# A change to a kernel

A Trainium2 kernel in raw Bass. Each change is traced through the code before it is run; then its result is given, and at the end why.

## The inputs

From the reference program:

~~~python
kernel_name = 'mk_hybrid_d1_jaxref_r8_1a0f43'
~~~

The reference program's inputs, by name, type and shape:

~~~text
L0_attn_a_x: float32 [2, 1024, 256]
L0_attn_a_Wq: float32 [256, 256]
L0_attn_a_Wk: float32 [256, 256]
L0_attn_a_Wv: float32 [256, 256]
L0_attn_a_Wo: float32 [256, 256]
L0_attn_b_attn_norm_w: float32 [256]
L0_attn_b_Wq: float32 [256, 256]
L0_attn_b_Wk: float32 [256, 256]
L0_attn_b_Wv: float32 [256, 256]
L0_attn_b_conv_q: float32 [256, 4]
L0_attn_b_conv_k: float32 [256, 4]
L0_attn_b_conv_v: float32 [256, 4]
L0_attn_b_Wbeta: float32 [32, 256]
L0_attn_b_out_norm_w: float32 [256]
L0_attn_b_Wout: float32 [256, 256]
L0_attn_b_mlp_norm_w: float32 [256]
L0_attn_b_Wgate: float32 [704, 256]
L0_attn_b_Wup: float32 [704, 256]
L0_attn_b_Wdown: float32 [256, 704]
L0_ffn_w_up_q: int32 [1024, 256]
L0_ffn_w_up_scale: float32 [1024, 4]
L0_ffn_b_up: float32 [1024]
L0_ffn_w_up_lora_a: float32 [256, 16]
L0_ffn_w_up_lora_b: float32 [16, 1024]
L0_ffn_w_down_q: int32 [256, 1024]
L0_ffn_w_down_scale: float32 [256, 16]
L0_ffn_b_down: float32 [256]
L0_ffn_w_down_lora_a: float32 [1024, 16]
L0_ffn_w_down_lora_b: float32 [16, 256]
~~~

## The kernel

This version passes the check below. Parts that the changes do not touch are left out, as marked.

~~~python
import concourse.bass as bass
from concourse import mybir
from contextlib import ExitStack
F32 = mybir.dt.float32
BF16 = mybir.dt.bfloat16
I32 = mybir.dt.int32
ACT = mybir.ActivationFunctionType
ALU = mybir.AluOpType
AX = mybir.AxisListType
B, T, D = 2, 1024, 256
H, DK = 32, 8
W = 128
NB = T // W
BT = B * W
KT = D // 128
HH = D // 128
HPH = H // HH
FF = 1024
FT = FF // 128
RANK = 16
QBLK = 64
INTER = 704
IT = (INTER + 127) // 128
TAPS = 4
C = 4
NC_ = W // C
VH = 2
VR = DK // VH
# ... lines 29 to 36 left out
LOG_EXP_SET = "natural_log_exp_and_others"
LN_EPS, RMS_EPS, L2_MIN2 = 1e-5, 1e-6, 1e-24
HALF = FT // 2
SUB = 32
# ... lines 41 to 46 left out
def layer_program(nc, a):
    with ExitStack() as ctx:
        def sb(name, shape, dt=F32):
            return ctx.enter_context(nc.sbuf_tensor(name, shape, dt))
        def sem(name):
            return ctx.enter_context(nc.semaphore(name))
        q_pieces = nc.dram_tensor("q_pieces", (NB, 3, HH, 128, B, W), BF16, kind="Internal").ap()
        k_pieces = nc.dram_tensor("k_pieces", (3, HH, 128, B, W + T), BF16, kind="Internal").ap()
# ... lines 55 to 58 left out
        ident = sb("ident", [128, 128])
        ones = sb("ones", [128, 128])
        head_sum = sb("head_sum", [128, 128])
        to_lanes = sb("to_lanes", [128, B * HH, 128])
        edge_mask_f = sb("edge_mask_f", [128, 2 * SUB])
        tri_mask_f = sb("tri_mask_f", [128, 2 * W])
        identb = sb("identb", [128, 128], BF16)
        edge_mask = sb("edge_mask", [128, 2 * SUB], BF16)
        tri_mask = sb("tri_mask", [128, 2 * W], BF16)
        stack_cols = sb("stack_cols", [128, 2])
        eps = sb("eps", [128, 6])
        wqkv_a = sb("wqkv_a", [128, KT, 3 * D])
        wo_a = sb("wo_a", [128, KT, D])
        wqkv_b = sb("wqkv_b", [128, KT, 3 * D])
        wbeta = sb("wbeta", [128, KT, B, 128])
        wout_b = sb("wout_b", [128, KT, D])
        wgu = sb("wgu", [128, KT, 2 * INTER])
        wdown_b = sb("wdown_b", [128, IT, D])
        norm_w = sb("norm_w", [128, 3, KT])
        conv_w = sb("conv_w", [128, 3, HH, TAPS])
        w_up = sb("w_up", [128, KT, FF])
        w_dn = sb("w_dn", [128, FT, D])
# ... lines 81 to 85 left out
        tok_c = sb("tok_c", [128, B, D])
        feat_c = sb("feat_c", [128, KT, B, W])
# ... lines 88 to 91 left out
        sq = sb("sq", [128, D])
# ... lines 93 to 100 left out
        x2 = sb("x2", [128, B, D])
        z = sb("z", [128, B, D])
        x2_c = sb("x2_c", [128, B, D])
        z_c = sb("z_c", [128, B, D])
        hid = sb("hid", [128, FT, BT])
        hid_c = sb("hid_c", [128, HALF, BT])
        sqk = sb("sqk", [128, 2, HH * BT])
        conv = sb("conv", [128, 3, HH * BT])
        pieces = conv[:].bitcast(BF16).rearrange("p s (a t) -> p (s a) t", a=2).rearrange("p (s j) t -> p s j t", s=2)
        rest = sqk
        x_next = x2
        tok_next = sqk[:, 0].rearrange("p (b d) -> p b d", b=B)
        q_stack = sb("q_stack", [128, 2, HPH, W], BF16)
        k_stack = sb("k_stack", [128, 2, HPH, 2 * W], BF16)
        v_ext = sb("v_ext", [128, B, 2, H, VE])
# ... lines 116 to 128 left out
        tm = sb("tm", [128, NC_, C, C])
        mm_ = sb("mm_", [128, C, C, NC_])
        tmp_t = sb("tmp_t", [128, NC_, C])
        k_til = sb("k_til", [128, NC_, C, DK])
        tmp_k = prodk.rearrange("p h b q c -> p (h b q c)")[:, 0:NC_ * C * DK].rearrange("p (c i k) -> p c i k", i=C, k=DK)
        lane_buf = sb("lane_buf", [128, NC_ * VR * C * (DK + 1)])
        first = lane_buf[:].rearrange("p (c v i k) -> p c v i k", v=VR, i=C, k=DK + 1)
        tmp_v = sb("tmp_v", [128, NC_, VR, C])
        u_l = sb("u_l", [128, NC_, VR, C])
        pair_l = u_l[:].rearrange("p c v i -> p (c v i)").rearrange("p (a c) -> p a c", c=NC_)
        state = sb("state", [128, NC_ + 1, VR, DK, C + 1])
        out_terms = lane_buf[:, 0:VR * W // 2 * (DK + C)].rearrange("p (v c i e) -> p v c i e", v=VR, i=C, e=DK + C)
        o_l = k_l[:].rearrange("p k t -> p (k t)")[:, 0:VR * W].rearrange("p (v c i) -> p v c i", v=VR, i=C)
        o_t = q_l[:, 0:DK // 2].rearrange("p k t -> p (k t)").rearrange("p (h b t) -> p h b t", h=HH, b=B)
        o_n = q_l[:, DK // 2:DK].rearrange("p k t -> p (k t)").rearrange("p (h b t) -> p h b t", h=HH, b=B)
        gate = probs[:, 0].rearrange("p (i t) -> p i t", i=2)
# ... lines 145 to 153 stand in the diff
        consts_cast = sem("consts_cast")
        weights_scaled = sem("weights_scaled")
        zeroed = sem("zeroed")
        pad_out = sem("pad_out")
        x_loaded = sem("x_loaded")
        x_used = sem("x_used")
        vstep = sem("vstep")
        astep = sem("astep")
        gstep = sem("gstep")
# ... lines 163 to 173 left out
        qkv_done = sem("qkv_done")
        piece1 = sem("piece1")
        rest1 = sem("rest1")
        piece2 = sem("piece2")
        piece3 = sem("piece3")
        v_done = sem("v_done")
# ... lines 180 to 182 left out
        stack_init = sem("stack_init")
# ... lines 184 to 251 left out
        out_stored = sem("out_stored")
        inner = [(i, min(128, INTER - 128 * i)) for i in range(IT)]
        N_UNITS = B * H // 2
        STACK_DMAS = 2 * len(PIECE_PAIRS) + 1
# ... lines 256 to 262 stand in the diff
            (conv_w[:], a["conv_w"]),
            (wqkv_b[:], a["wqkv_b"].rearrange("(k p) n -> p k n", p=128)),
            (wbeta[:], a["wbeta"].rearrange("(k p) b n -> p k b n", p=128)),
            (norm_w[:], a["norm_w"]),
# ... lines 267 to 281 stand in the diff
        def terms_of(engine, cs, steps=range(C)):
            qc = q_l[:].rearrange("p k (c i) -> p i c k", i=C)
            n_c = cs.stop - cs.start
            for i in steps:
                for v in range(VR):
                    engine.tensor_tensor(out_terms[:, v, :, i, 0:DK], state[:, cs, v, :, C], qc[:, i, cs, :], ALU.mult)
                last = engine.tensor_tensor(
                    out_terms[:, :, :, i, DK:DK + C],
                    mm_[:, i, :, cs].rearrange("p j (o c) -> p o c j", o=1).broadcast_to([128, VR, n_c, C]),
                    u_l[:, cs].rearrange("p c v j -> p v c j"), ALU.mult)
# ... lines 292 to 323 stand in the diff
                sp.dma_start(x_next[:], x_v[bass.ds(n, 1)].rearrange("n p b d -> (n p) b d")).then_inc(x_loaded, 16)
            def load_residual(n):
                sp.wait_ge(x_used, n + 1)
                sp.dma_start(x_in[:], x_v[bass.ds(n, 1)].rearrange("n p b d -> (n p) b d")).then_inc(x_again, 16)
            def load_stacks(n, g):
                b, hh = divmod(g, HH)
                sp.dma_start(q_stack[MROW:MROW + 3, g % 2], a["zero_rows"]).then_inc(stacks_in[g % 2], 16)
                for r, (i, j) in enumerate(PIECE_PAIRS):
                    rows = slice(r * DK, (r + 1) * DK)
                    sp.dma_start(q_stack[rows, g % 2], q_pieces[bass.ds(n, 1), i, hh, :, b, :].rearrange(
                        "n (h d) t -> d (n h) t", d=DK)).then_inc(stacks_in[g % 2], 16)
                    sp.dma_start(k_stack[rows, g % 2], k_pieces[j, hh, :, b, bass.ds(n * W, 2 * W)].rearrange(
                        "(h d) t -> d h t", d=DK)).then_inc(stacks_in[g % 2], 16)
            def load_pad(n):
                for ring in range(2):
                    sp.dma_start(k_stack[PADROW:PADROW + 1, ring],
                                 a["pad_row"][:, n * W:(n + 2) * W].rearrange("a (o t) -> a o t", o=1)
                                 .broadcast_to([1, HPH, 2 * W])).then_inc(pad_in, 16)
            def pieces_to_dram(n):
                sp.wait_ge(piece3, n * 2 + 2)
                for p in range(3):
# ... lines 345 to 347 left out
                    for hh in range(HH):
                        sp.dma_start(k_pieces[p, hh, :, :, bass.ds(n * W + W, W)],
                                     pieces[:, 1, p, hh * BT:(hh + 1) * BT].rearrange("p (b t) -> p b t", b=B)
                                     ).then_inc(pieces_out, 16)
            def load_max(n, g):
                sp.wait_ge(m_copied, n * NG + g + 1)
                for j in range(3):
                    sp.dma_start(q_stack[MROW + j:MROW + j + 1, g % 2], m_rows[j * HPH:(j + 1) * HPH, g % 2, :]
# ... lines 356 to 364 left out
            def to_lanes_dma(n, after_c):
                sp.wait_ge(unit_ready, n * 2 + 2)
                sp.wait_ge(silu_ready, n * 3 + 3)
                for s, dst in enumerate((lane_q, lane_k, lane_v)):
                    for hh in range(HH):
                        sp.dma_start(dst[:, hh].rearrange("b p t -> p b t"),
# ... lines 371 to 375 left out
                for src, dst in ((lane_q, q_l), (lane_k, k_l)):
                    sp.dma_start(dst[:].rearrange("p k t -> p (k t)"),
                                 src.rearrange("b hh (h o d) t -> (b hh h) o (d t)", o=1, d=DK)
                                 .broadcast_to([B * H, VH, DK * W])).then_inc(lanes_in, 16)
                sp.dma_start(v_l[:].rearrange("p k t -> p (k t)"),
                             lane_v.rearrange("b hh (h v) t -> (b hh h) (v t)", v=VR)).then_inc(lanes_in, 16)
            def body(t, scan=True, following=True, front=True):
# ... lines 383 to 403 left out
                    load_residual(t + 2)
                if following:
                    to_lanes_dma(n, scan)
                if scan:
# ... lines 408 to 417 stand in the diff
            body(-1, scan=False)
            with sp.Fori(0, NB - 2) as t:
                body(t)
            body(NB - 2, front=False)
            body(NB - 1, following=False, front=False)
            sp.wait_ge(out_stored, 16 * NB + 16)
        @block.gpsimd
        def _(pool):
            pool.memset(q_stack[:], 0.0).then_inc(zeroed, 1)
            pool.memset(v_ext[:], 0.0).then_inc(gstep, 1)
            pool.wait_ge(gstep, 1)
            pool.memset(v_ext[:, :, :, :, DK:DK + 1], 1.0).then_inc(zeroed, 1)
            pool.memset(raw[:], 0.0).then_inc(zeroed, 1)
# ... lines 431 to 437 stand in the diff
                nonlocal steps
                steps += 1
                ins.then_inc(gstep, 1)
                pool.wait_ge(gstep, steps)
            def first_terms(n):
                pool.wait_ge(scanned, n + 1)
                terms_of(pool, slice(0, NC_ // 2)).then_inc(terms_ready, 1)
            def ffn_bias(n):
                pool.wait_ge(x1_ready, n + 1)
                pool.wait_ge(tok_ready, n * 3 + 2)
                for b in range(B):
                    last = pool.tensor_tensor(x1[:, b], x1[:, b], b_dn[:], ALU.add)
                last.then_inc(x1b_ready, 1)
            def residual(n):
                pool.wait_ge(y_ready, n + 1)
                pool.tensor_tensor(x2_c[:], x2_c[:], z_c[:], ALU.add).then_inc(xy_ready, 1)
            def ffn_bias_c(n):
                pool.wait_ge(tok_c_ready, n * 2 + 2)
                for b in range(B):
                    last = pool.tensor_tensor(z_c[:, b], z_c[:, b], b_dn[:], ALU.add)
                last.then_inc(x3b_ready, 1)
            def til(n):
# ... lines 460 to 462 left out
                for j in range(C):
                    for i in range(j, C):
                        dst = first[:, :, :, i, DK] if j == 0 else tmp_v[:, :, :, i]
                        last = pool.tensor_tensor(dst, tm[:, :, i, j:j + 1].broadcast_to([128, NC_, VR]),
                                                  vc[:, :, :, j], ALU.mult)
                    if j:
                        done(last)
                        last = pool.tensor_tensor(first[:, :, :, j:C, DK], first[:, :, :, j:C, DK],
                                                  tmp_v[:, :, :, j:C], ALU.add)
                    done(last)
                pool.nop().then_inc(til_ready, 1)
            def body(t, scan=True, following=True):
# ... lines 475 to 485 left out
                pool.sem_clear(gstep)
            body(-1, scan=False)
            with pool.Fori(0, NB - 2) as t:
                body(t)
            body(NB - 2)
# ... lines 491 to 500 stand in the diff
                steps += 1
                ins.then_inc(astep, 1)
                act.wait_ge(astep, steps)
            def rsqrt(dst, src, tmp, e, scale):
                done(act.activation(tmp, src, ACT.Ln, bias=eps[:, e:e + 1], scale=scale))
                return act.activation(dst, tmp, ACT.Exp, scale=-0.5)
# ... lines 507 to 521 left out
            def hold(n):
                act.wait_ge(z_ready, n + 1)
                act.wait_ge(out_stored, n * 16 + 16)
# ... lines 525 to 532 left out
            def piece_second(n):
                for s in range(2):
                    act.wait_ge(rest1, n * 2 + s + 1)
                    act.copy(pieces[:, s, 1], rest[:, s]).then_inc(piece2, 1)
            def values_out(n):
                act.wait_ge(qkv_done, n * 3 + 3)
                for b in range(B):
                    last = act.copy(v_ext[:, b, 1, :, 0:DK],
                                    bank[2][:, b * D:(b + 1) * D].rearrange("p (h d) -> p h d", d=DK))
                last.then_inc(v_done, 1)
# ... lines 543 to 581 left out
            def ffn(n, lo, hi):
                for i in range(lo, hi):
                    act.wait_ge(hid_done, n * FT + i + 1)
                    act.activation(hid[:, i, :], bank[1 + i % 2][:, 0:BT], ACT.Relu,
                                   bias=b_up[:, i:i + 1]).then_inc(hid_ready, 1)
            def norms_z(n):
# ... lines 588 to 591 left out
                rsqrt(rstd[:], lnv[:], lnt[:], 1, 1.0 / D).then_inc(sq_rstd, 1)
# ... lines 593 to 601 left out
            def silu_twice(n, s):
# ... lines 603 to 605 left out
                if s < 2:
                    act.wait_ge(silu_ready, n * 3 + s + 1)
                    act.activation(sqk[:, s], conv[:, s], ACT.Square).then_inc(sq_ready, 1)
            def l2_norms(n):
                for s in range(2):
# ... lines 611 to 613 left out
                    act.activation(sqk[:, s], sqk[:, s], ACT.Exp, scale=-0.5).then_inc(rn_ready, 1)
# ... lines 615 to 620 left out
            def output_rstd(n):
                act.wait_ge(oss_done, n + 1)
                rsqrt(rs_o[:], bank[6][:, 0:BT], rs_o[:], 1, 1.0 / D).then_inc(ors_ready, 1)
            def y_norm(n):
# ... lines 625 to 627 left out
                rsqrt(rstd_c[:], lnv_c[:], lnt_c[:], 1, 1.0 / D).then_inc(rstd_c_ready, 1)
            def gate_of(n, i):
                m = inner[i][1]
                act.wait_ge(gu_done, n * IT + i + 1)
                if i >= 2:
                    act.wait_ge(act_ready, n * IT + i - 1)
# ... lines 634 to 637 left out
            def ffn_c(n, lo, hi):
                for i in range(lo, hi):
                    act.wait_ge(hid_c_done, n * FT + i + 1)
# ... lines 641 to 644 left out
            def body(t, scan=True, following=True, front=True):
# ... lines 646 to 656 left out
                if following:
                    ffn(n, 2, FT)
# ... lines 659 to 682 left out
                if scan:
                    for i in range(2, IT):
                        gate_of(t, i)
                nc.scalar.preload_act_table_set(LOG_EXP_SET)
# ... lines 687 to 689 left out
                    norm_c(t)
                if following:
                    pairs_out(n)
                if scan:
# ... lines 694 to 708 stand in the diff
                body(t)
            body(NB - 2, front=False)
            body(NB - 1, following=False, front=False)
        AHEAD = 4
# ... lines 713 to 715 left out
        AHEAD = 4
        MAX_AT = [16 + k // PER for k in range(2 * UPG)] + [69 + k // PER for k in range(2 * UPG)]
        PIECES_AT = [(0, 18), (1, 20), (2, 71), (3, 73)]
        OUT_AT, NEXT_AT = (50, 68), (90, 98)
# ... lines 720 to 757 stand in the diff
                steps += 1
                ins.then_inc(vstep, 1)
                return steps
            def done(ins):
                dve.wait_ge(vstep, mark(ins))
            def flat(x):
                return x[:].rearrange("p b d -> p (b d)")
            def variance(src, st, m_v, ready):
                for b in range(B):
                    last = dve.bn_stats(st[:, b], src[:, b])
                done(last)
# ... lines 769 to 771 left out
            def subtract_scale(src, dst, m_v, rs, rs_sem, rs_count):
                dve.wait_ge(rs_sem, rs_count)
                for b in range(B):
                    last = dve.tensor_scalar(dst[:, b], src[:, b], m_v[:, b, 0:1], rs[:, b:b + 1],
                                             ALU.subtract, ALU.mult)
                return last
            def normalise(src, dst, st, m_v, rs, ready, rs_sem, rs_count):
                variance(src, st, m_v, ready)
                return subtract_scale(src, dst, m_v, rs, rs_sem, rs_count)
# ... lines 781 to 785 left out
            def rests_first(n):
                for s in range(2):
                    dve.wait_ge(piece1, n * 2 + s + 1)
                    dve.tensor_tensor(rest[:, s], bank[6 + s][:], pieces[:, s, 0], ALU.subtract).then_inc(rest1, 1)
# ... lines 790 to 799 left out
            def max_piece(n, g, step, before):
                nm = nmx[:, g]
                if step == 0:
                    dve.wait_ge(max_done, n * N_UNITS + (g + 1) * UPG)
                    return mark(dve.tensor_scalar(nm, mx[:, g], -1.0, None, ALU.mult))
                dve.wait_ge(vstep, before)
# ... lines 806 to 813 left out
            def out_scale(n, g):
# ... lines 815 to 818 left out
                dve.tensor_tensor(
                    tok[:, b, hh * 128:(hh + 1) * 128].rearrange("p (h d) -> p h d", d=DK), ov[:, :, 0:DK],
                    rden[:].rearrange("p (h o) -> p h o", o=1).broadcast_to([128, HPH, DK]),
                    ALU.mult).then_inc(o_scaled, 1)
            def first_residual(n):
# ... lines 824 to 826 left out
                dve.nop().then_inc(x1_ready, 1)
                normalise(x1, tok, stats, mv, rstd, vars_ready, rstd_ready, n * 2 + 1).then_inc(tok_ready, 1)
            def second_residual(n, after_c):
# ... lines 830 to 834 left out
                dve.nop().then_inc(x_used, 1)
# ... lines 836 to 843 left out
            def convolve(n, s, front):
# ... lines 845 to 847 left out
                for tap in range(TAPS):
                    for hh in range(HH):
                        src = raw[:, s, hh, :, tap:tap + W]
                        dst = conv[:, s, hh * BT:(hh + 1) * BT].rearrange("p (b t) -> p b t", b=B)
# ... lines 852 to 867 left out
            def units(n):
                for s in range(2):
                    dve.wait_ge(rn_ready, n * 2 + s + 1)
                    dve.tensor_tensor(conv[:, s], conv[:, s], sqk[:, s], ALU.mult).then_inc(unit_ready, 1)
# ... lines 872 to 897 left out
            def inverse_rows(n):
# ... lines 899 to 908 left out
                dve.nop().then_inc(tm_ready, 1)
# ... lines 910 to 939 left out
            def scan(n, lo, hi, following, front):
# ... lines 941 to 944 left out
                for c in range(lo, hi):
# ... lines 946 to 951 left out
                    dve.wait_ge(vstep, at)
# ... lines 953 to 955 left out
                    dve.wait_ge(vstep, at)
# ... lines 957 to 962 left out
                    dve.wait_ge(vstep, at)
# ... lines 964 to 966 left out
                    dve.wait_ge(vstep, at)
                    if (c + 1) * (DK + 1) >= NC_ // 2 * (DK + C) > c * (DK + 1):
                        dve.nop().then_inc(scanned, 1)
# ... lines 970 to 986 left out
            def y_of(n):
                dve.wait_ge(wout_done, n + 1)
                dve.wait_ge(held, n + 1)
                dve.tensor_tensor(flat(z_c), bank[6][:], flat(z_c), ALU.add).then_inc(y_ready, 1)
# ... lines 991 to 996 left out
            def act_of(n, i):
                m = inner[i][1]
                dve.wait_ge(gate_ready, n * IT + i + 1)
                if i == HALF:
                    dve.wait_ge(mlp_half, n + 1)
                dve.tensor_tensor(hid_c[0:m, i % HALF], bank[6 + i % 2][0:m, BT:2 * BT], gate[0:m, i % 2],
                                  ALU.mult).then_inc(act_ready, 1)
# ... lines 1004 to 1018 left out
            def body(t, has_scan=True, following=True, front=True):
# ... lines 1020 to 1032 left out
                if following:
                    out_scale(n, 3)
                    dve.wait_ge(o_scaled, n * 4 + 4)
                    dve.nop().then_inc(tok_ready, 1)
# ... lines 1037 to 1074 left out
                if has_scan:
                    for i in range(HALF, IT):
# ... lines 1077 to 1086 left out
                    inverse_head(n)
                    inverse_rows(n)
                    til_keys(n)
                    scan(n, 0, AHEAD, False, False)
# ... lines 1091 to 1100 stand in the diff
                body(t)
            body(NB - 2, front=False)
# ... lines 1103 to 1121 stand in the diff
                for k in range(KT):
                    for b in range(B):
                        at = (k * B + b) * W
                        last = pe.transpose(dst_bank[:, at:at + W], src[:, b, k * 128:(k + 1) * 128], ident[:])
# ... lines 1126 to 1136 left out
            def to_tokens(dst, src, w, tiles):
                for b in range(B):
                    for k, m in tiles:
                        last = pe.matmul(dst[:, b * D:(b + 1) * D], src[0:m, k, b * W:(b + 1) * W],
                                         w[0:m, k, :], start=(k == 0), stop=(k == tiles[-1][0]))
                return last
            def to_tokens_c(w, tiles, final):
                for b in range(B):
                    for k, m in tiles:
                        last = pe.matmul(bank[4 + b][:, 0:D], hid_c[0:m, k % HALF, b * W:(b + 1) * W],
                                         w[0:m, k, :], start=(k == 0), stop=(k == final))
                return last
            def queries_keys(n, s):
                if s == 0:
                    pe.wait_ge(feat_next, n + 1)
                for hh in range(HH):
                    for k in range(KT):
                        last = pe.matmul(bank[6 + s][:, hh * BT:(hh + 1) * BT],
                                         wqkv_a[:, k, s * D + hh * 128:s * D + (hh + 1) * 128],
                                         fc[:, k], start=(k == 0), stop=(k == KT - 1))
                last.then_inc(qkv_done, 1)
            def values_in(n, b):
                for k in range(KT):
                    last = pe.matmul(bank[2][:, b * D:(b + 1) * D], feat_c[:, k, b, :],
                                     wqkv_a[:, k, 2 * D:3 * D], start=(k == 0), stop=(k == KT - 1))
                if b == B - 1:
                    last.then_inc(qkv_done, 1)
            def scores_max(n, g, lo, hi):
                if lo == 0:
                    pe.wait_ge(stacks_in[g % 2], (n * (NG // 2) + g // 2 + 1) * 16 * STACK_DMAS)
                for v in range(lo, hi):
# ... lines 1168 to 1172 left out
                    for e in range(2):
                        pe.matmul(edges[:, :, e * W:e * W + SUB], identb[:],
                                  edge_mask[:, e * SUB:(e + 1) * SUB].rearrange("p (o s) -> p o s", o=1)
                                  .broadcast_to([128, 2, SUB]), start=(e == 0), stop=False, skip_group_check=True)
                    for hp in range(2):
                        for s in range(W // SUB):
                            last = pe.matmul(pb[s * SUB:(s + 1) * SUB, hp * SPAN:(hp + 1) * SPAN],
                                             q_stack[:, g % 2, 2 * v + hp, s * SUB:(s + 1) * SUB],
# ... lines 1181 to 1183 left out
            def turn_max(n, g):
# ... lines 1185 to 1189 left out
                pe.transpose(bank_b[0:5 * HPH, 0:W], mpieces[:, g].rearrange("p j h -> p (j h)"),
                             identb[:]).then_inc(m_turned, 1)
# ... lines 1192 to 1230 left out
            def attention(n, after_c, front):
                for pair in range(NG // 2):
# ... lines 1233 to 1239 left out
                    if pair == 0:
                        pe.wait_ge(v_done, n + 1)
                        if after_c:
                            pe.wait_ge(out_stored, n * 16)
# ... lines 1244 to 1265 left out
                to_tokens(bank[1], f, wo_a, [(k, 128) for k in range(KT)]).then_inc(wo_done, 1)
                if front:
                    values_in(n + 1, 1)
            def ffn_up(n, lo, hi, front):
                if lo == 0:
                    turn_a(n, 2)
                    pe.wait_ge(x1_ready, n + 1)
                    if front:
                        pe.wait_ge(v_done, n + 2)
                for i in range(lo, hi):
                    if i >= 2:
                        pe.wait_ge(hid_ready, n * FT + i - 1)
# ... lines 1278 to 1281 left out
            def ffn_down(n):
                pe.wait_ge(hid_ready, n * FT + FT)
                to_tokens(bank[3], hid, w_dn, [(k, 128) for k in range(FT)]).then_inc(ffn_done, 1)
# ... lines 1285 to 1298 left out
            def square_sums(n):
                for s in range(2):
                    pe.wait_ge(raw_ready, n * 3 + s + 1)
                    pe.wait_ge(sq_ready, n * 2 + s + 1)
                    pe.matmul(bank[1 + s][:], head_sum[:], sqk[:, s], start=True, stop=True).then_inc(ss_done, 1)
# ... lines 1304 to 1312 left out
            def output_sums(n, front):
                pe.wait_ge(osq_ready, n + 1)
                if front:
                    pe.wait_ge(rest1, n * 2 + 6)
# ... lines 1317 to 1320 left out
            def output_product(n):
                pe.wait_ge(on_ready, n + 1)
                pe.wait_ge(ors_ready, n + 1)
                to_tokens(bank[6], o_n.rearrange("p k b t -> p k (b t)"), wout_b,
                          [(k, 128) for k in range(KT)]).then_inc(wout_done, 1)
            def gate_up(n, i):
# ... lines 1327 to 1330 left out
                if i >= 2:
                    pe.wait_ge(act_ready, n * IT + i - 1)
                for g in range(2):
                    for k in range(KT):
                        last = pe.matmul(bank[6 + i % 2][0:m, g * BT:(g + 1) * BT],
                                         wgu[:, k, g * INTER + 128 * i:g * INTER + 128 * i + m],
                                         fc[:, k], start=(k == 0), stop=(k == KT - 1))
                last.then_inc(gu_done, 1)
            def mlp_down(n, half, following):
                if half == 0:
                    if following:
                        pe.wait_ge(beta_exp, n + 2)
                    pe.wait_ge(act_ready, n * IT + HALF)
                    to_tokens_c(wdown_b, inner[:HALF], IT - 1).then_inc(mlp_half, 1)
                else:
                    pe.wait_ge(act_ready, n * IT + IT)
                    to_tokens_c(wdown_b, inner[HALF:], IT - 1).then_inc(mlp_done, 1)
            def ffn_c_up(n, lo, hi):
                for i in range(lo, hi):
                    if i == 0:
                        pe.wait_ge(feat_c_ready, n * 2 + 2)
                    if i >= 2:
                        pe.wait_ge(hid_c_ready, n * FT + i - 1)
                    for k in range(KT):
                        last = pe.matmul(bank[6 + i % 2][:, 0:BT], w_up[:, k, i * 128:(i + 1) * 128],
                                         fc[:, k], start=(k == 0), stop=(k == KT - 1))
                    last.then_inc(hid_c_done, 1)
            def ffn_c_down(n, half):
                pe.wait_ge(hid_c_ready, n * FT + (half + 1) * HALF)
                to_tokens_c(w_dn, [(k, 128) for k in range(half * HALF, (half + 1) * HALF)], FT - 1
                            ).then_inc((ffn_c_half, ffn_c_done)[half], 1)
            def body(t, scan=True, following=True, front=True):
                n = t + 1
                if following:
                    attention(n, scan, front)
                    ffn_up(n, 0, HALF, front)
                    ffn_up(n, HALF, FT, front)
# ... lines 1368 to 1375 left out
                if scan:
                    turn_c(t, 1)
                    for i in range(IT):
# ... lines 1379 to 1385 left out
                    pairs(n)
                if scan:
                    turn_c(t, 2)
                    ffn_c_up(t, 0, HALF + 2)
# ... lines 1390 to 1400 stand in the diff
            body(NB - 2, front=False)
            body(NB - 1, following=False, front=False)
def kernel(**inputs):
    import numpy as np
# ... lines 1405 to 1410 left out
    rows = lambda v: v.reshape(-1, 128).T
    ar = {
        "x": g[A + "x"],
        "wqkv_a": np.concatenate([g[A + "Wq"].T, g[A + "Wk"].T, g[A + "Wv"].T], axis=1),
        "wo_a": g[A + "Wo"].T,
        "wqkv_b": np.concatenate([g[Bp + "Wq"].T, g[Bp + "Wk"].T, g[Bp + "Wv"].T], axis=1),
        "wout_b": g[Bp + "Wout"].T,
        "wgu": np.concatenate([g[Bp + "Wgate"].T, g[Bp + "Wup"].T], axis=1),
        "wdown_b": g[Bp + "Wdown"].T,
        "norm_w": np.stack([rows(g[Bp + n]) for n in ("attn_norm_w", "out_norm_w", "mlp_norm_w")], axis=1),
        "conv_w": np.stack([g[Bp + n].reshape(HH, 128, TAPS).transpose(1, 0, 2)
                            for n in ("conv_q", "conv_k", "conv_v")], axis=1),
        "q_up": g[Fp + "w_up_q"].T, "s_up": g[Fp + "w_up_scale"].T, "b_up": rows(g[Fp + "b_up"]),
        "lora_a_up": g[Fp + "w_up_lora_a"].T, "lora_b_up": g[Fp + "w_up_lora_b"],
        "q_dn": g[Fp + "w_down_q"].T, "s_dn": g[Fp + "w_down_scale"].T, "b_dn": g[Fp + "b_down"][None],
        "lora_a_dn": g[Fp + "w_down_lora_a"].T, "lora_b_dn": g[Fp + "w_down_lora_b"],
    }
    wb = np.zeros((D, B, B, H, VH), np.float32)
    for b in range(B):
        wb[:, b, b] = g[Bp + "Wbeta"].T[:, :, None]
    ar["wbeta"] = wb.reshape(D, B, B * H * VH)
    p = np.arange(128)
    ar["ident"] = np.eye(128, dtype=np.float32)
    ar["ones"] = np.ones((128, 128), np.float32)
    ar["head_sum"] = (p[:, None] // DK == p[None] // DK).astype(np.float32)
# ... lines 1436 to 1440 left out
    ar["edge_mask"] = np.concatenate([np.where(c32 < q32, -BIG, 0), np.where(c32 > q32, -BIG, 0)], 1).astype(np.float32)
    ar["tri_mask"] = np.concatenate([np.where(p[:, None] < p[None], -BIG, 0),
# ... lines 1443 to 1446 left out
    ar["stack_cols"] = cols
    ar["eps"] = np.tile(np.array([[LN_EPS, RMS_EPS, -L2_MIN2, L2_MIN2, 1, -1]], np.float32), (128, 1))
# ... lines 1449 to 1454 left out
    for name, v in ar.items():
        v = np.ascontiguousarray(v)
        arrays[f"in_{name}"] = v
        aps[name] = nc.dram_tensor(f"in_{name}", v.shape, mybir.dt.from_np(v.dtype), kind="ExternalInput").ap()
    aps["out"] = nc.dram_tensor("out_x", (B, T, D), F32, kind="ExternalOutput").ap()
# ... lines 1460 to 1462 left out
~~~

## The check

Each version is built for the chip and then run in the instruction-level simulator with its race detector on. The run must end, and the outputs must be finite and agree with the reference within bounds. A version can fail by a data race, a semaphore race, a deadlock, NaN or inf, wrong values, a read of memory that it has not written, or a refusal by the build. The simulator fills memory that was never written with NaN and refuses most reads of bytes that still belong to an earlier tile. The race detector takes semaphore waits and drains, with what follows from them, as order. Queue order serves between TensorE's matmuls and transposes, except in the row-tile case below; on another engine it does not order a compute instruction's write after an earlier compute instruction's read, whatever the distance. It also counts as data races, when nothing orders them, two engines on one PSUM bank and 32-partition quadrant, reads included; two matmuls from different row tiles of one tiling mode into one bank and quadrant; and two Pool instructions in which different Q7 cores both read or both write the same 16 partitions, the cores being counted from each operand's start partition. A wait on an engine's compute instruction covers its earlier compute instructions. Most reads of SBUF or PSUM bytes last written under another tensor's name are refused, padding included.

## Change 1, to the kernel above

~~~diff
--- before.py
+++ after.py
@@ -145,9 +145,11 @@
         bank = [ctx.enter_context(nc.psum_tensor(f"bank{i}", [128, 512], F32)) for i in range(8)]
         score_bank = (bank[3], bank[4], bank[6])
         bank_b = bank[0][:, :].bitcast(BF16)
+        early_in = sem("early_in")
         consts_in = sem("consts_in")
         weights_in = sem("weights_in")
         quant_in = sem("quant_in")
+        dequantised = sem("dequantised")
         lora_in = sem("lora_in")
         lora_prod = sem("lora_prod")
         lora_added = sem("lora_added")
@@ -256,7 +258,6 @@
         x_v = a["x"].rearrange("b (n p) d -> n p b d", p=W)
         out_v = a["out"].rearrange("b (n p) d -> n p b d", p=W)
         plain = [
-            (wqkv_a[:], a["wqkv_a"].rearrange("(k p) n -> p k n", p=128)),
             (wo_a[:], a["wo_a"].rearrange("(k p) n -> p k n", p=128)),
             (b_up[:], a["b_up"]),
             (b_dn[:], a["b_dn"].broadcast_to([128, D])),
@@ -267,15 +268,18 @@
             (wout_b[:], a["wout_b"].rearrange("(k p) n -> p k n", p=128)),
             (wgu[:], a["wgu"].rearrange("(k p) n -> p k n", p=128)),
         ]
-        consts = [(ident[:], a["ident"]), (ones[:], a["ones"]), (head_sum[:], a["head_sum"]),
+        early = [(ident[:], a["ident"]), (eps[:], a["eps"])]
+        consts = [(ones[:], a["ones"]), (head_sum[:], a["head_sum"]),
                   (to_lanes[:], a["to_lanes"]), (edge_mask_f[:], a["edge_mask"]),
-                  (tri_mask_f[:], a["tri_mask"]), (stack_cols[:], a["stack_cols"]), (eps[:], a["eps"])]
-        q_up = k_stack[:, 0].rearrange("p a b -> p (a b)").bitcast(I32)
-        q_dn = k_stack[:, 1].rearrange("p a b -> p (a b)").bitcast(I32)
+                  (tri_mask_f[:], a["tri_mask"]), (stack_cols[:], a["stack_cols"])]
+        staged = state[:].rearrange("p c v k j -> p (c v k j)").bitcast(I32)
+        q_up = staged[:, 0:KT * FF]
+        q_dn = staged[:, KT * FF:KT * FF + FT * D]
         s_up = lane_buf[:, 0:KT * FF]
         s_dn = lane_buf[:, KT * FF:KT * FF + FT * D]
-        lora_a_up = sqk[0:RANK, 0, 0:D]
-        lora_b_dn = sqk[0:RANK, 0, D:2 * D]
+        small = u_l[:].rearrange("p c v i -> p (c v i)")
+        lora_a_up = small[0:RANK, 0:D]
+        lora_b_dn = small[0:RANK, D:2 * D]
         lora_b_up = hid[0:RANK, 0:4, :].rearrange("p a b -> p (a b)")
         lora_a_dn = hid[0:RANK, 4:8, :].rearrange("p a b -> p (a b)")
         block = ctx.enter_context(nc.Block())
@@ -292,32 +296,6 @@
             return last
         @block.sync
         def _(sp):
-            for dst, src in consts:
-                sp.dma_start(dst, src).then_inc(consts_in, 16)
-            sp.dma_start(q_up.rearrange("p (k n) -> p k n", k=KT),
-                         a["q_up"].rearrange("(k p) n -> p k n", p=128)).then_inc(quant_in, 16)
-            sp.dma_start(q_dn.rearrange("p (k n) -> p k n", k=FT),
-                         a["q_dn"].rearrange("(k p) n -> p k n", p=128)).then_inc(quant_in, 16)
-            for half in range(128 // QBLK):
-                rows = slice(half * QBLK, (half + 1) * QBLK)
-                for k in range(KT):
-                    sp.dma_start(s_up[rows, k * FF:(k + 1) * FF],
-                                 a["s_up"][2 * k + half:2 * k + half + 1, :].broadcast_to([QBLK, FF])
-                                 ).then_inc(quant_in, 16)
-                for k in range(FT):
-                    sp.dma_start(s_dn[rows, k * D:(k + 1) * D],
-                                 a["s_dn"][2 * k + half:2 * k + half + 1, :].broadcast_to([QBLK, D])
-                                 ).then_inc(quant_in, 16)
-            for dst, src in [(lora_a_up, a["lora_a_up"]), (lora_b_dn, a["lora_b_dn"]),
-                             (lora_b_up, a["lora_b_up"]), (lora_a_dn, a["lora_a_dn"])]:
-                sp.dma_start(dst, src).then_inc(lora_in, 16)
-            sp.wait_ge(zeroed, 1)
-            for p in range(3):
-                for hh in range(HH):
-                    sp.dma_start(k_pieces[p, hh, :, :, 0:W],
-                                 q_stack[:, 0, 0:B, :]).then_inc(pad_out, 16)
-            sp.wait_ge(pad_out, 16 * 3 * HH)
-            sp.wait_ge(stack_init, 2)
             def load_x(n, after_c):
                 if after_c:
                     sp.wait_ge(held, n - 1)
@@ -408,10 +386,25 @@
                     sp.wait_ge(out_ready, t + 1)
                     sp.dma_start(out_v[bass.ds(t, 1)].rearrange("n p b d -> (n p) b d"), z_c[:]
                                  ).then_inc(out_stored, 16)
+            for dst, src in early:
+                sp.dma_start(dst, src).then_inc(early_in, 16)
             load_x(0, False)
+            for dst, src in consts:
+                sp.dma_start(dst, src).then_inc(consts_in, 16)
+            sp.wait_ge(zeroed, 1)
+            for p in range(3):
+                for hh in range(HH):
+                    sp.dma_start(k_pieces[p, hh, :, :, 0:W],
+                                 q_stack[:, 0, 0:B, :]).then_inc(pad_out, 16)
+            for dst, src in plain:
+                sp.dma_start(dst, src).then_inc(weights_in, 16)
+            for i, m in inner:
+                sp.dma_start(wdown_b[0:m, i, :], a["wdown_b"][128 * i:128 * i + m, :]).then_inc(weights_in, 16)
             load_residual(0)
             pieces_to_dram(0)
             sp.wait_ge(pieces_out, 144)
+            sp.wait_ge(pad_out, 16 * 3 * HH)
+            sp.wait_ge(stack_init, 2)
             for g in range(2):
                 load_stacks(0, g)
             load_pad(0)
@@ -431,7 +424,7 @@
             pool.memset(mpieces[:], 0.0).then_inc(zeroed, 1)
             pool.memset(tm[:], 0.0).then_inc(zeroed, 1)
             pool.memset(mm_[:], 0.0).then_inc(zeroed, 1)
-            pool.memset(state[:], 0.0).then_inc(zeroed, 1)
+            pool.memset(state[:, NC_], 0.0).then_inc(zeroed, 1)
             pool.sem_clear(gstep)
             steps = 0
             def done(ins):
@@ -491,10 +484,21 @@
             body(NB - 1, following=False)
         @block.scalar
         def _(act):
-            for dst, src in plain:
-                act.dma_start(dst, src).then_inc(weights_in, 16)
-            for i, m in inner:
-                act.dma_start(wdown_b[0:m, i, :], a["wdown_b"][128 * i:128 * i + m, :]).then_inc(weights_in, 16)
+            nc.scalar.preload_act_table_set(LOG_EXP_SET)
+            act.dma_start(wqkv_a[:], a["wqkv_a"].rearrange("(k p) n -> p k n", p=128)).then_inc(early_in, 16)
+            act.dma_start(q_up.rearrange("p (k n) -> p k n", k=KT),
+                          a["q_up"].rearrange("(k p) n -> p k n", p=128)).then_inc(quant_in, 16)
+            act.dma_start(q_dn.rearrange("p (k n) -> p k n", k=FT),
+                          a["q_dn"].rearrange("(k p) n -> p k n", p=128)).then_inc(quant_in, 16)
+            for half in range(128 // QBLK):
+                rows = slice(half * QBLK, (half + 1) * QBLK)
+                for scales, name, tiles in ((s_up, "s_up", KT), (s_dn, "s_dn", FT)):
+                    src = a[name].rearrange("(k h) n -> h k n", h=128 // QBLK)[half:half + 1]
+                    act.dma_start(scales[rows].rearrange("p (k n) -> p k n", k=tiles),
+                                  src.broadcast_to([QBLK, tiles, src.shape[2]])).then_inc(quant_in, 16)
+            for dst, src in [(lora_a_up, a["lora_a_up"]), (lora_b_dn, a["lora_b_dn"]),
+                             (lora_b_up, a["lora_b_up"]), (lora_a_dn, a["lora_a_dn"])]:
+                act.dma_start(dst, src).then_inc(lora_in, 16)
             steps = 0
             def done(ins):
                 nonlocal steps
@@ -694,15 +698,15 @@
                     turn_c(t, 2)
                     ffn_c(t, 0, FT)
                 act.sem_clear(astep)
-            act.wait_ge(consts_in, 16 * len(consts))
-            act.wait_ge(weights_in, 16 * (len(plain) + IT))
-            nc.scalar.preload_act_table_set(LOG_EXP_SET)
+            act.wait_ge(early_in, 16 * (len(early) + 1))
             norm_next(0)
             turn_next(0)
             piece_first(0, 0, False)
             piece_first(0, 1, False)
+            act.wait_ge(zeroed, 7)
             values_out(0)
             piece_second(0)
+            act.wait_ge(weights_in, 16 * (len(plain) + IT))
             act.sem_clear(astep)
             body(-1, scan=False)
             with act.Fori(0, NB - 2) as t:
@@ -720,38 +724,6 @@
         CUTS = (26, 30, NC_)
         @block.vector
         def _(dve):
-            dve.wait_ge(consts_in, 16 * len(consts))
-            dve.tensor_copy(identb[:], ident[:])
-            dve.tensor_copy(edge_mask[:], edge_mask_f[:])
-            dve.tensor_copy(tri_mask[:], tri_mask_f[:]).then_inc(consts_cast, 1)
-            dve.wait_ge(quant_in, 16 * (2 + 2 * (KT + FT)))
-            dve.scalar_tensor_tensor(out=w_up[:].rearrange("p k n -> p (k n)"), in0=q_up, scalar=-7.5,
-                                     in1=s_up, op0=ALU.add, op1=ALU.mult)
-            dve.scalar_tensor_tensor(out=w_dn[:].rearrange("p k n -> p (k n)"), in0=q_dn, scalar=-7.5,
-                                     in1=s_dn, op0=ALU.add, op1=ALU.mult).then_inc(vstep, 1)
-            dve.wait_ge(vstep, 1)
-            dve.wait_ge(lora_prod, 1)
-            for k in range(KT):
-                for c in range(2):
-                    w = w_up[:, k, c * 512:(c + 1) * 512]
-                    dve.tensor_tensor(w, w, bank[2 * k + c][:], ALU.add)
-            for k in range(FT // 2):
-                w = w_dn[:, 2 * k:2 * k + 2, :].rearrange("p a n -> p (a n)")
-                dve.tensor_tensor(w, w, bank[4 + k][:], ALU.add).then_inc(lora_added, 1)
-            dve.wait_ge(weights_in, 16 * (len(plain) + IT))
-            for k in range(KT):
-                for w, i in ((wqkv_b[:, k], 0), (wbeta[:, k], 0), (wout_b[:, k], 1), (wgu[:, k], 2)):
-                    last = dve.tensor_scalar(w, w, norm_w[:, i, k:k + 1], None, ALU.mult)
-            last.then_inc(weights_scaled, 1)
-            dve.wait_ge(zeroed, 7)
-            dve.wait_ge(pad_out, 16 * 3 * HH)
-            dve.tensor_scalar(q_stack[:], q_stack[:], stack_cols[:, 0:1], None, ALU.add).then_inc(stack_init, 1)
-            dve.memset(k_stack[:], 0.0).then_inc(vstep, 1)
-            dve.wait_ge(vstep, 2)
-            dve.tensor_scalar(k_stack[:], k_stack[:], stack_cols[:, 1:2], None, ALU.add).then_inc(stack_init, 1)
-            dve.sem_clear(vstep)
-            dve.nop().then_inc(x_used, 1)
-            dve.nop().then_inc(out_stored, 16)
             steps = 0
             def mark(ins):
                 nonlocal steps
@@ -1091,10 +1063,42 @@
                 if has_scan:
                     result(t)
                 dve.sem_clear(vstep)
+            dve.nop().then_inc(x_used, 1)
+            dve.nop().then_inc(out_stored, 16)
+            dve.wait_ge(early_in, 16 * (len(early) + 1))
             norm_next_vars(0)
             norm_next_apply(0)
+            dve.wait_ge(zeroed, 7)
+            dve.wait_ge(consts_in, 16 * len(consts))
+            dve.wait_ge(pad_out, 16 * 3 * HH)
+            dve.tensor_scalar(q_stack[:], q_stack[:], stack_cols[:, 0:1], None, ALU.add).then_inc(stack_init, 1)
+            done(dve.memset(k_stack[:], 0.0))
+            dve.tensor_scalar(k_stack[:], k_stack[:], stack_cols[:, 1:2], None, ALU.add).then_inc(stack_init, 1)
             rests_first(0)
             rests_second(0)
+            dve.wait_ge(consts_in, 16 * len(consts))
+            dve.tensor_copy(identb[:], ident[:])
+            dve.tensor_copy(edge_mask[:], edge_mask_f[:])
+            dve.tensor_copy(tri_mask[:], tri_mask_f[:]).then_inc(consts_cast, 1)
+            dve.wait_ge(quant_in, 16 * (2 + 2 * (128 // QBLK)))
+            dve.scalar_tensor_tensor(out=w_up[:].rearrange("p k n -> p (k n)"), in0=q_up, scalar=-7.5,
+                                     in1=s_up, op0=ALU.add, op1=ALU.mult)
+            dve.scalar_tensor_tensor(out=w_dn[:].rearrange("p k n -> p (k n)"), in0=q_dn, scalar=-7.5,
+                                     in1=s_dn, op0=ALU.add, op1=ALU.mult).then_inc(dequantised, 1)
+            dve.wait_ge(dequantised, 1)
+            dve.wait_ge(lora_prod, 1)
+            for k in range(KT):
+                for c in range(2):
+                    w = w_up[:, k, c * 512:(c + 1) * 512]
+                    dve.tensor_tensor(w, w, bank[2 * k + c][:], ALU.add)
+            for k in range(FT // 2):
+                w = w_dn[:, 2 * k:2 * k + 2, :].rearrange("p a n -> p (a n)")
+                dve.tensor_tensor(w, w, bank[4 + k][:], ALU.add).then_inc(lora_added, 1)
+            dve.wait_ge(weights_in, 16 * (len(plain) + IT))
+            for k in range(KT):
+                for w, i in ((wqkv_b[:, k], 0), (wbeta[:, k], 0), (wout_b[:, k], 1), (wgu[:, k], 2)):
+                    last = dve.tensor_scalar(w, w, norm_w[:, i, k:k + 1], None, ALU.mult)
+            last.then_inc(weights_scaled, 1)
             dve.sem_clear(vstep)
             body(-1, has_scan=False)
             with dve.Fori(0, NB - 2) as t:
@@ -1103,19 +1107,6 @@
             body(NB - 1, following=False, front=False)
         @block.tensor
         def _(pe):
-            pe.wait_ge(lora_in, 64)
-            for k in range(KT):
-                for c in range(2):
-                    pe.matmul(bank[2 * k + c][:], lora_a_up[:, k * 128:(k + 1) * 128],
-                              lora_b_up[:, c * 512:(c + 1) * 512], start=True, stop=True)
-            for k in range(FT):
-                last = pe.matmul(bank[4 + k // 2][:, (k % 2) * D:(k % 2 + 1) * D],
-                                 lora_a_dn[:, k * 128:(k + 1) * 128], lora_b_dn, start=True, stop=True)
-            last.then_inc(lora_prod, 1)
-            pe.wait_ge(lora_added, FT // 2)
-            pe.wait_ge(weights_scaled, 1)
-            pe.wait_ge(consts_cast, 1)
-            pe.wait_ge(stack_init, 2)
             f = feat[:].rearrange("p k b t -> p k (b t)")
             fc = feat_c[:].rearrange("p k b t -> p k (b t)")
             def turn(src, dst_bank):
@@ -1390,11 +1381,27 @@
                     ffn_c_down(t, 0)
                     ffn_c_up(t, HALF + 2, FT)
                     ffn_c_down(t, 1)
+            pe.wait_ge(early_in, 16 * (len(early) + 1))
             turn_next(0)
             queries_keys(0, 0)
             queries_keys(0, 1)
             values_in(0, 0)
             values_in(0, 1)
+            pe.wait_ge(rest1, 2)
+            pe.wait_ge(v_done, 1)
+            pe.wait_ge(lora_in, 64)
+            for k in range(KT):
+                for c in range(2):
+                    pe.matmul(bank[2 * k + c][:], lora_a_up[:, k * 128:(k + 1) * 128],
+                              lora_b_up[:, c * 512:(c + 1) * 512], start=True, stop=True)
+            for k in range(FT):
+                last = pe.matmul(bank[4 + k // 2][:, (k % 2) * D:(k % 2 + 1) * D],
+                                 lora_a_dn[:, k * 128:(k + 1) * 128], lora_b_dn, start=True, stop=True)
+            last.then_inc(lora_prod, 1)
+            pe.wait_ge(lora_added, FT // 2)
+            pe.wait_ge(weights_scaled, 1)
+            pe.wait_ge(consts_cast, 1)
+            pe.wait_ge(stack_init, 2)
             body(-1, scan=False)
             with pe.Fori(0, NB - 2) as t:
                 body(t)
~~~

### Trace

1. Hunks in order.
 - Semaphores `early_in` and `dequantised` are added.
 - `wqkv_a` leaves `plain`. `ident` and `eps` move from `consts` to `early`.
 - `q_up`, `q_dn` move from `k_stack` to `state`. `lora_a_up`, `lora_b_dn` move from `sqk` to `u_l`.
 - SP: the setup block is taken out of the head and re-issued in part after `load_x(0, False)`. The plain weights now go on SP. The `pad_out` and `stack_init` waits move behind `pieces_out`.
 - Pool: memset of `state[:, NC_]` only.
 - ACT: table preload first, then `wqkv_a`, quant, scale and LoRA DMAs. Its waits become `early_in`, then `zeroed`, then `weights_in`.
 - DVE: setup moves behind `norm_next_apply(0)`, in two parts around the rests.
 - PE: the LoRA products move behind `values_in(0, 1)`, with waits on `rest1` and `v_done`.

2. Do the staged sizes fit? `state` has 33·4·8·5 = 5280 elements per partition. `staged` uses 2·1024 + 8·256 = 4096 of them. `state[:, NC_]` is elements 5120 to 5279, so the Pool memset and the quant DMAs touch disjoint bytes. `lane_buf` has 32·4·4·9 = 4608, above 4096. `u_l` has 32·4·4 = 512, exactly `2 * D`. All are views of one tensor each, so names do not change. No SBUF tensor is added.

3. Are the DMA counts right?
 - `early_in`: two SP DMAs plus `wqkv_a` on ACT give 48, and all three waits use `16 * (len(early) + 1)` = 48. Two queues add to it, but only the full total is waited for; the Trainium skill's DMA page says only the full count means that the data landed.
 - `quant_in`: 2 plus 2 halves × 2 names = 6 DMAs, 96; DVE waits `16 * (2 + 2 * (128 // QBLK))` = 96.
 - `lora_in`: 4 DMAs, 64.
 - `weights_in`: `plain` is one shorter on both the issuing and the waiting side, plus IT = 6.
 - `pad_out`: 6 DMAs, 96.
 - `pieces_out` keeps its 144.

4. Does the merged scale DMA carry the right rows? `"(k h) n -> h k n"` with h = 2 sends row 2k + half to `[half, k]`, the row of the removed loop. `[half:half+1]` has shape [1, k, n] and broadcasts to [64, tiles, n], with n = 1024 or 256. The destination `scales[rows]` splits as `(k n)` with the same k. The repeat is on the source, which the skill allows. Values are unchanged.

5. Who writes what the prologue now reads early? `norm_next` and `turn_next` need `x_next` (loaded by `load_x`, which counts `x_loaded`), `eps` and `ident`. `queries_keys` and `values_in` need `wqkv_a`. DVE, ACT and PE each wait for `early_in` 48. The bodies of `norm_next_vars` and `turn_next` are left out; the printed `turn` uses only `ident`. ACT's `rsqrt` uses `eps` and the table set loaded at the top.

6. ACT lost its `consts_in` wait. Does it use another constant? Printed ACT code uses `eps` and `b_up`; `b_up` is in `plain`, and `act.wait_ge(weights_in, ...)` precedes `body(-1)`. Pool's `b_dn` comes behind `x1_ready`, which DVE raises only after its `weights_in` wait. PE's `ones` and `head_sum` follow `consts_cast`, itself behind DVE's `consts_in`.

7. `values_out(0)` writes `v_ext[..., 0:DK]`, which Pool zeroes. Is that ordered? The new `act.wait_ge(zeroed, 7)` stands in front. Pool's seven increments are q_stack, v_ext ones, raw, mpieces, tm, mm_, state; the ones memset follows the `gstep` wait on the zero memset. That closes the write after write.

8. The q_stack chain: Pool memset, `zeroed` 1, SP pad DMAs read, `pad_out` 96, DVE adds `stack_cols` in place. DVE waits for `zeroed` 7, `consts_in` and `pad_out` first. `k_stack` is no longer staged into; its memset is closed by `done` before the add. SP waits for `pad_out` and `stack_init` 2 before `load_stacks` and `load_pad`, so both the padding in `k_pieces` and the stacks are ready.

9. `vstep` bookkeeping: the starting clear is gone, but the old increments on `vstep` in setup are gone too (`dequantised` replaces one and `done` counts the other). Thus `steps` starts at 0 with the semaphore at 0, and the memset is counted through `mark`. The clear before `body(-1)` remains. The body's reset of `steps` is in left-out lines, but the old prologue already counted steps in `variance` before the same clear.

10. Do the LoRA matmuls overwrite live PSUM? They write banks 0 to 7. Before them, `queries_keys` filled 6 and 7 and `values_in` filled 2. `rests_first` waits on `piece1` from ACT, reads `bank[6 + s]` and raises `rest1`; PE waits for 2, which covers both readers. `values_out` reads bank 2 and raises `v_done`; PE waits for 1. The bank of `turn_next` is read before `feat_next`, waited for in `queries_keys`. Could `rests_second` read banks 6 or 7 after `rest1`? Its lines are left out. However `output_sums` also takes `rest1` as the release when front is set, and `rest` in `sqk` already holds the remainder, so the printed lines point to no bank read there.

11. After that, DVE reads all eight banks behind `lora_prod`; PE resumes only at `lora_added` 4, whose last increment covers the earlier adds. ACT in that span is in `piece_second` (SBUF to SBUF), then a wait, then a body whose PSUM reads wait for PE. No bank conflict shows.

12. Reuse of the staging buffers. DVE's two `scalar_tensor_tensor` read `state` and `lane_buf`; `dve.wait_ge(dequantised, 1)` orders later DVE writes after those reads, and Pool's `til` writes to `lane_buf` follow the later DVE increments. PE's reads of `u_l` and `hid` end before `lora_prod`, on which DVE waits; ACT's write to `hid` follows `hid_done`, a later PE matmul. `sqk` is now free for `tok_next` and `rest`, which are written before the LoRA matmuls, and LoRA no longer lies there.

13. `state` is no longer zeroed apart from slot 32. Slots 0 to 25.6 hold integers, the rest up to 31 nothing. Is any read before the scan writes it? The reads printed are `state[:, cs, v, :, C]` in `terms_of`, after `scanned`. The scan's own lines are left out; the extra slot NC_ holds the state carried over from the last block, so its zero is the one needed if slot 0 is filled from it and every other slot is written in order. The printed lines do not prove this, and it remains the main doubt.

14. Deadlock? DVE's `norm_next` needs ACT and SP's load, both issued first. `pad_out` needs only Pool's first memset. `rests_first` needs `piece1`, that needs PE's `qkv_done`, that needs `feat_next`: no back edge. `rests_second` needs `piece2`, after `values_out`, after `qkv_done` 3, all before PE's new waits. PE's `rest1` 2 and `v_done` 1 then come, `lora_prod` releases DVE, `weights_scaled` releases PE. SP's `load_residual(0)` needs `x_used` 1, raised by DVE's first nop; `piece3` comes from the rests; `stack_init` is already raised. Every DMA that DVE waits for in the prologue is issued before SP's own first wait on `piece3`. No cycle.

15. `out_stored` gets its first 16 from a DVE nop, earlier than before. The first SP increment needs `out_ready`, reached only after `hold` has taken 16, so one increment alone can meet that wait.

16. Weighing: counts, PSUM releases and buffer reuse all close. The riskiest new access is the LoRA write into banks 2, 6 and 7, closed by `pe.wait_ge(rest1, 2)` and `pe.wait_ge(v_done, 1)`. The unseen scan reads of `state` leave some doubt of NaN. The forecast is a pass.

Verdict before the run: it passes the check (chance of passing: 82 in 100).

### Result

The version passed the check.

## Why change 1 passed

A near version failed with a data race:

~~~text
RaceCondition: Single-core race (core 0)
WRITE(v_ext) without proper synchronization with prior op WRITE(v_ext) which is Pool instruction #6, but this WRITE is only synchronized with Pool instructions through #4.
Prior Instruction I-574 :  PL Memset out=[dt.float32@v_ext_set:[[2048, 128], [1, 2048]]] mode=Const constant=0  update:S[gstep]++1
Current Instruction I-810 : ACT TensorCopy wait:S[qkv_done]>=3 out=[dt.float32@v_ext_set+512:[[2048, 128], [16, 32], [1, 8]]] in=[dt.float32@bank2_set:[[512, 128], [1, 256]]] 
~~~

From that version to this one:

~~~diff
--- before.py
+++ after.py
@@ -397,4 +397,8 @@
                     sp.dma_start(k_pieces[p, hh, :, :, 0:W],
                                  q_stack[:, 0, 0:B, :]).then_inc(pad_out, 16)
+            for dst, src in plain:
+                sp.dma_start(dst, src).then_inc(weights_in, 16)
+            for i, m in inner:
+                sp.dma_start(wdown_b[0:m, i, :], a["wdown_b"][128 * i:128 * i + m, :]).then_inc(weights_in, 16)
             load_residual(0)
             pieces_to_dram(0)
@@ -422,8 +426,4 @@
             pool.memset(mm_[:], 0.0).then_inc(zeroed, 1)
             pool.memset(state[:, NC_], 0.0).then_inc(zeroed, 1)
-            for dst, src in plain:
-                pool.dma_start(dst, src).then_inc(weights_in, 16)
-            for i, m in inner:
-                pool.dma_start(wdown_b[0:m, i, :], a["wdown_b"][128 * i:128 * i + m, :]).then_inc(weights_in, 16)
             pool.sem_clear(gstep)
             steps = 0
@@ -704,4 +704,5 @@
             piece_first(0, 0, False)
             piece_first(0, 1, False)
+            act.wait_ge(zeroed, 7)
             values_out(0)
             piece_second(0)
@@ -1080,5 +1081,5 @@
             dve.tensor_copy(edge_mask[:], edge_mask_f[:])
             dve.tensor_copy(tri_mask[:], tri_mask_f[:]).then_inc(consts_cast, 1)
-            dve.wait_ge(quant_in, 16 * (2 + 2 * (KT + FT)))
+            dve.wait_ge(quant_in, 16 * (2 + 2 * (128 // QBLK)))
             dve.scalar_tensor_tensor(out=w_up[:].rearrange("p k n -> p (k n)"), in0=q_up, scalar=-7.5,
                                      in1=s_up, op0=ALU.add, op1=ALU.mult)
~~~

The easiest break is `values_out(0)`, which now runs early in the prologue. It writes `v_ext[:, b, 1, :, 0:DK]`, bytes that Pool also clears with `pool.memset(v_ext[:], 0.0)`.

Before the change, PE held `queries_keys` and `values_in` (though not the LoRA matmuls) behind `pe.wait_ge(stack_init, 2)`, and DVE raised `stack_init` only after `dve.wait_ge(zeroed, 7)`. So `qkv_done` 3 implied that the memset had finished. The change moves PE's wait behind `values_in(0, 1)` and that path is gone.

The new `act.wait_ge(zeroed, 7)` replaces it. The seventh increment follows the memset of the ones, and that one follows `pool.wait_ge(gstep, 1)`, raised by the zero memset.

The near version lacks this ACT line. Its message names the pair: Pool I-574, the memset that updates `gstep`, as Pool instruction #6, and ACT I-810, waiting only for `qkv_done` 3 and synchronized with Pool through #4. The `q_stack` memset stands directly before I-574 in Pool's code, so #4 likely lies before both memsets; the printed lines do not show which instruction it is.

The deciding rule, that two writes from different engines need a semaphore path between them, is in the check and the message; the Trainium skill's architecture page also has engines ordered only by semaphores. On a chip a late memset could erase the values (not run).

The trace in hindsight. The forecast was right. Step 7 decided it: it found the `v_ext` write pair and closed it with `act.wait_ge(zeroed, 7)` and the `gstep` wait, the line that the near version lacks. Recounted, 5280, 4608, 512, 96 and seven increments all hold.



Step 10 on `rests_second`, step 13 on the scan's reads of `state`, and step 15 on `out_ready` rested partly on left-out lines. The pass settles all three for the simulator: no bank race, no NaN from `state`, no semaphore race on `out_stored`. Step 16 named the LoRA write into banks 2, 6 and 7 as the riskiest; no run shows that one failing.

To carry over. When prologue work is moved ahead of a wait, list every initialising write that the old wait covered through other engines, and check that each engine which now writes those bytes earlier has its own wait reaching that initialisation.
